# Layer-0 product tiles split between the Vector and GpSimd engines via VECTOR_TILES

A Trainium2 kernel in raw Bass, reviewed for correctness before it was run.

## The reference

~~~python
import numpy as np
import jax
import jax.numpy as jnp
def _softmax(x, axis=-1):
    return jax.nn.softmax(x, axis=axis)
def _gelu(x):
    return jax.nn.gelu(x, approximate=True)
def _silu(x):
    return jax.nn.silu(x)
def _sigmoid(x):
    return jax.nn.sigmoid(x)
def _layernorm(x, axis=-1, eps=1e-05):
    m = jnp.mean(x, axis=axis, keepdims=True)
    v = jnp.var(x, axis=axis, keepdims=True)
    return (x - m) / jnp.sqrt(v + eps)
def _scatter_add(tgt, idx, src, axis=0):
    return tgt.at[idx].add(src)
def _segment_sum(src, seg, n):
    return jax.ops.segment_sum(src, seg, n)
kernel_name = 'mk_dlrm_tower_d1_rec_r8_2c91ea'
def setup_inputs(seed: int=0):
    np.random.seed(seed)
    _w = jnp.asarray
    def _rec_inputs():
        import jax
        import jax.numpy as jnp
        _tk = jax.random.key(seed)
        dense_ctx = jax.random.normal(jax.random.fold_in(_tk, 190), (1024, 16), jnp.float32)
        ids = jnp.stack([jax.random.randint(jax.random.fold_in(_tk, 200 + f), (1024,), 0, v, jnp.int32) for f, v in enumerate([1250, 125000, 1000, 125000, 1000, 12500, 1250, 1000, 1000, 125000, 1000, 1000, 1250, 125000, 1000, 12500, 125000, 1000, 1250, 125000, 12500, 1000, 1250, 12500, 12500, 125000, 1000, 1000, 1000, 1250, 12500, 12500])], axis=1)
        tbl_0 = 0.05 * jax.random.normal(jax.random.fold_in(_tk, 500 + 0), (1250, 16), jnp.float32)
        tbl_1 = 0.05 * jax.random.normal(jax.random.fold_in(_tk, 500 + 1), (125000, 16), jnp.float32)
        tbl_2 = 0.05 * jax.random.normal(jax.random.fold_in(_tk, 500 + 2), (1000, 16), jnp.float32)
        tbl_3 = 0.05 * jax.random.normal(jax.random.fold_in(_tk, 500 + 3), (125000, 16), jnp.float32)
        tbl_4 = 0.05 * jax.random.normal(jax.random.fold_in(_tk, 500 + 4), (1000, 16), jnp.float32)
        tbl_5 = 0.05 * jax.random.normal(jax.random.fold_in(_tk, 500 + 5), (12500, 16), jnp.float32)
        tbl_6 = 0.05 * jax.random.normal(jax.random.fold_in(_tk, 500 + 6), (1250, 16), jnp.float32)
        tbl_7 = 0.05 * jax.random.normal(jax.random.fold_in(_tk, 500 + 7), (1000, 16), jnp.float32)
        tbl_8 = 0.05 * jax.random.normal(jax.random.fold_in(_tk, 500 + 8), (1000, 16), jnp.float32)
        tbl_9 = 0.05 * jax.random.normal(jax.random.fold_in(_tk, 500 + 9), (125000, 16), jnp.float32)
        tbl_10 = 0.05 * jax.random.normal(jax.random.fold_in(_tk, 500 + 10), (1000, 16), jnp.float32)
        tbl_11 = 0.05 * jax.random.normal(jax.random.fold_in(_tk, 500 + 11), (1000, 16), jnp.float32)
        tbl_12 = 0.05 * jax.random.normal(jax.random.fold_in(_tk, 500 + 12), (1250, 16), jnp.float32)
        tbl_13 = 0.05 * jax.random.normal(jax.random.fold_in(_tk, 500 + 13), (125000, 16), jnp.float32)
        tbl_14 = 0.05 * jax.random.normal(jax.random.fold_in(_tk, 500 + 14), (1000, 16), jnp.float32)
        tbl_15 = 0.05 * jax.random.normal(jax.random.fold_in(_tk, 500 + 15), (12500, 16), jnp.float32)
        tbl_16 = 0.05 * jax.random.normal(jax.random.fold_in(_tk, 500 + 16), (125000, 16), jnp.float32)
        tbl_17 = 0.05 * jax.random.normal(jax.random.fold_in(_tk, 500 + 17), (1000, 16), jnp.float32)
        tbl_18 = 0.05 * jax.random.normal(jax.random.fold_in(_tk, 500 + 18), (1250, 16), jnp.float32)
        tbl_19 = 0.05 * jax.random.normal(jax.random.fold_in(_tk, 500 + 19), (125000, 16), jnp.float32)
        tbl_20 = 0.05 * jax.random.normal(jax.random.fold_in(_tk, 500 + 20), (12500, 16), jnp.float32)
        tbl_21 = 0.05 * jax.random.normal(jax.random.fold_in(_tk, 500 + 21), (1000, 16), jnp.float32)
        tbl_22 = 0.05 * jax.random.normal(jax.random.fold_in(_tk, 500 + 22), (1250, 16), jnp.float32)
        tbl_23 = 0.05 * jax.random.normal(jax.random.fold_in(_tk, 500 + 23), (12500, 16), jnp.float32)
        tbl_24 = 0.05 * jax.random.normal(jax.random.fold_in(_tk, 500 + 24), (12500, 16), jnp.float32)
        tbl_25 = 0.05 * jax.random.normal(jax.random.fold_in(_tk, 500 + 25), (125000, 16), jnp.float32)
        tbl_26 = 0.05 * jax.random.normal(jax.random.fold_in(_tk, 500 + 26), (1000, 16), jnp.float32)
        tbl_27 = 0.05 * jax.random.normal(jax.random.fold_in(_tk, 500 + 27), (1000, 16), jnp.float32)
        tbl_28 = 0.05 * jax.random.normal(jax.random.fold_in(_tk, 500 + 28), (1000, 16), jnp.float32)
        tbl_29 = 0.05 * jax.random.normal(jax.random.fold_in(_tk, 500 + 29), (1250, 16), jnp.float32)
        tbl_30 = 0.05 * jax.random.normal(jax.random.fold_in(_tk, 500 + 30), (12500, 16), jnp.float32)
        tbl_31 = 0.05 * jax.random.normal(jax.random.fold_in(_tk, 500 + 31), (12500, 16), jnp.float32)
        _rk = jax.random.fold_in(_tk, 7)
        W_top1 = 0.0693375 * jax.random.normal(jax.random.fold_in(_tk, 801), (208, 512), jnp.float32)
        W_top2 = 0.0441942 * jax.random.normal(jax.random.fold_in(_tk, 802), (512, 256), jnp.float32)
        W_top3 = 0.0625 * jax.random.normal(jax.random.fold_in(_tk, 803), (256, 1), jnp.float32)
        b_top1 = jnp.zeros((512,), jnp.float32)
        b_top2 = jnp.zeros((256,), jnp.float32)
        return (dense_ctx, ids, tbl_0, tbl_1, tbl_2, tbl_3, tbl_4, tbl_5, tbl_6, tbl_7, tbl_8, tbl_9, tbl_10, tbl_11, tbl_12, tbl_13, tbl_14, tbl_15, tbl_16, tbl_17, tbl_18, tbl_19, tbl_20, tbl_21, tbl_22, tbl_23, tbl_24, tbl_25, tbl_26, tbl_27, tbl_28, tbl_29, tbl_30, tbl_31, W_top1, b_top1, W_top2, b_top2, W_top3)
    dense_ctx, ids, tbl_0, tbl_1, tbl_2, tbl_3, tbl_4, tbl_5, tbl_6, tbl_7, tbl_8, tbl_9, tbl_10, tbl_11, tbl_12, tbl_13, tbl_14, tbl_15, tbl_16, tbl_17, tbl_18, tbl_19, tbl_20, tbl_21, tbl_22, tbl_23, tbl_24, tbl_25, tbl_26, tbl_27, tbl_28, tbl_29, tbl_30, tbl_31, W_top1, b_top1, W_top2, b_top2, W_top3 = _rec_inputs()
    def _L0_rec_setup():
        import jax, jax.numpy as jnp
        import numpy as np
        B, M, D = (2048, 32, 16)
        LAYERS = [64, 64, 64]
        key = jax.random.key(seed)
        ks = jax.random.split(key, 4)
        inp = {'embeddings': jax.random.normal(ks[0], (B, M, D), dtype=jnp.float32)}
        hk_1 = M
        for i, hk in enumerate(LAYERS):
            scale = (2.0 / (M * hk_1 + hk)) ** 0.5
            inp[f'W{i}'] = jax.random.normal(ks[i + 1], (M, hk_1, hk), dtype=jnp.float32) * scale
            hk_1 = hk
        return inp
    _L0_rec_all = _L0_rec_setup()
    _L0_rec_in = {k: v for k, v in _L0_rec_all.items() if k in ('W0', 'W1', 'W2')}
    del _L0_rec_all
    return {'dense_ctx': dense_ctx, 'ids': ids, 'tbl_0': tbl_0, 'tbl_1': tbl_1, 'tbl_2': tbl_2, 'tbl_3': tbl_3, 'tbl_4': tbl_4, 'tbl_5': tbl_5, 'tbl_6': tbl_6, 'tbl_7': tbl_7, 'tbl_8': tbl_8, 'tbl_9': tbl_9, 'tbl_10': tbl_10, 'tbl_11': tbl_11, 'tbl_12': tbl_12, 'tbl_13': tbl_13, 'tbl_14': tbl_14, 'tbl_15': tbl_15, 'tbl_16': tbl_16, 'tbl_17': tbl_17, 'tbl_18': tbl_18, 'tbl_19': tbl_19, 'tbl_20': tbl_20, 'tbl_21': tbl_21, 'tbl_22': tbl_22, 'tbl_23': tbl_23, 'tbl_24': tbl_24, 'tbl_25': tbl_25, 'tbl_26': tbl_26, 'tbl_27': tbl_27, 'tbl_28': tbl_28, 'tbl_29': tbl_29, 'tbl_30': tbl_30, 'tbl_31': tbl_31, 'W_top1': W_top1, 'b_top1': b_top1, 'W_top2': W_top2, 'b_top2': b_top2, 'W_top3': W_top3, 'L0_rec_W0': _L0_rec_in['W0'], 'L0_rec_W1': _L0_rec_in['W1'], 'L0_rec_W2': _L0_rec_in['W2']}
def reference(dense_ctx, ids, tbl_0, tbl_1, tbl_2, tbl_3, tbl_4, tbl_5, tbl_6, tbl_7, tbl_8, tbl_9, tbl_10, tbl_11, tbl_12, tbl_13, tbl_14, tbl_15, tbl_16, tbl_17, tbl_18, tbl_19, tbl_20, tbl_21, tbl_22, tbl_23, tbl_24, tbl_25, tbl_26, tbl_27, tbl_28, tbl_29, tbl_30, tbl_31, W_top1, b_top1, W_top2, b_top2, W_top3, L0_rec_W0, L0_rec_W1, L0_rec_W2):
    import jax
    import jax.numpy as jnp
    def _L0_rec_ref(embeddings, W0, W1, W2):
        import jax, jax.numpy as jnp
        import numpy as np
        B, M, D = (2048, 32, 16)
        LAYERS = [64, 64, 64]
        x0 = embeddings
        xk = x0
        outs = []
        for W in (W0, W1, W2):
            xk = jax.nn.relu(jnp.einsum('bmd,bhd,mhk->bkd', x0, xk, W))
            outs.append(jnp.sum(xk, axis=2))
        return jnp.concatenate(outs, axis=1)
    e = jnp.stack([tbl_0[ids[:, 0]], tbl_1[ids[:, 1]], tbl_2[ids[:, 2]], tbl_3[ids[:, 3]], tbl_4[ids[:, 4]], tbl_5[ids[:, 5]], tbl_6[ids[:, 6]], tbl_7[ids[:, 7]], tbl_8[ids[:, 8]], tbl_9[ids[:, 9]], tbl_10[ids[:, 10]], tbl_11[ids[:, 11]], tbl_12[ids[:, 12]], tbl_13[ids[:, 13]], tbl_14[ids[:, 14]], tbl_15[ids[:, 15]], tbl_16[ids[:, 16]], tbl_17[ids[:, 17]], tbl_18[ids[:, 18]], tbl_19[ids[:, 19]], tbl_20[ids[:, 20]], tbl_21[ids[:, 21]], tbl_22[ids[:, 22]], tbl_23[ids[:, 23]], tbl_24[ids[:, 24]], tbl_25[ids[:, 25]], tbl_26[ids[:, 26]], tbl_27[ids[:, 27]], tbl_28[ids[:, 28]], tbl_29[ids[:, 29]], tbl_30[ids[:, 30]], tbl_31[ids[:, 31]]], axis=1)
    z = _L0_rec_ref(e, L0_rec_W0, L0_rec_W1, L0_rec_W2)
    z = z.reshape(z.shape[0], -1)
    h = jnp.concatenate([z, dense_ctx], axis=1)
    h = jnp.maximum(h @ W_top1 + b_top1, 0.0)
    h = jnp.maximum(h @ W_top2 + b_top2, 0.0)
    y = h @ W_top3
    return y
_drawn_inputs = setup_inputs
def setup_inputs(seed=0):
    import zlib
    import numpy as np
    out = dict(_drawn_inputs(seed))
    spreads = {'b_top1': (0.0, 2.0), 'b_top2': (0.0, 0.8)}
    factors = {'tbl_0': 8.0,
     'tbl_1': 8.0,
     'tbl_2': 8.0,
     'tbl_3': 8.0,
     'tbl_4': 8.0,
     'tbl_5': 8.0,
     'tbl_6': 8.0,
     'tbl_7': 8.0,
     'tbl_8': 8.0,
     'tbl_9': 8.0,
     'tbl_10': 8.0,
     'tbl_11': 8.0,
     'tbl_12': 8.0,
     'tbl_13': 8.0,
     'tbl_14': 8.0,
     'tbl_15': 8.0,
     'tbl_16': 8.0,
     'tbl_17': 8.0,
     'tbl_18': 8.0,
     'tbl_19': 8.0,
     'tbl_20': 8.0,
     'tbl_21': 8.0,
     'tbl_22': 8.0,
     'tbl_23': 8.0,
     'tbl_24': 8.0,
     'tbl_25': 8.0,
     'tbl_26': 8.0,
     'tbl_27': 8.0,
     'tbl_28': 8.0,
     'tbl_29': 8.0,
     'tbl_30': 8.0,
     'tbl_31': 8.0,
     'L0_rec_W0': 3.688,
     'L0_rec_W1': 8.0,
     'L0_rec_W2': 8.0,
     'dense_ctx': 7.483}
    for name, (base, spread) in spreads.items():
        noise = np.random.default_rng([zlib.crc32(name.encode()), seed]).standard_normal(out[name].shape)
        drawn = base * np.exp(spread * noise) if base else spread * noise
        out[name] = jnp.asarray(drawn.astype(out[name].dtype))
    for name, factor in factors.items():
        out[name] = (out[name] * factor).astype(out[name].dtype)
    return out
~~~

## The kernel before

This version passed the check below.

~~~python
import concourse.bass as bass
from concourse import mybir
from contextlib import ExitStack
LAYER0_TILES = (0, 1, 2, 3, 4)
LAYER0_MATES = ((0, 16, 0), (16, 16, 67), (32, 16, 78), (48, 32, 11), (80, 16, 60), (96, 16, 67), (112, 16, 124))
VECTOR_TILES = {}
def cin_tower_kernel(nc, dense_t, ids, tables, w_top1, b_top1, w_top2, b_top2, w_top3,
                     w0_in, w0_swapped_in, w1_in, w2_in, y_out):
    fp32, i32 = mybir.dt.float32, mybir.dt.int32
    ALU, ACT = mybir.AluOpType, mybir.ActivationFunctionType
    P = 128
    BATCH, FIELDS = ids.shape
    EMB = tables[0].shape[1]
    HID = w1_in.shape[2]
    CTX = dense_t.shape[0]
    TOP1, TOP2 = w_top1.shape[1], w_top2.shape[1]
    BT = P
    TILES = BATCH // BT
    PAR = 2
    PERIODS = TILES * PAR
    HALF = 512
    N = 2 * HALF
    DH = HALF // BT
    QUAD = P // FIELDS
    ROWS = FIELDS * HID // P
    PAIRS = ROWS // 2
    L0 = len(LAYER0_TILES)
    RING0 = 4
    GROUPS = [(0, 4, 3), (4, 4, 2), (8, 2, 1), (10, 2, 1), (12, 2, 1), (14, 2, 1)]
    FIRST_SLOT = [sum(c * d for _, c, d in GROUPS[:g]) for g in range(len(GROUPS) + 1)]
    LISTS = 3
    AHEAD = 3
    RING = 3
    STEPS = 2 * ROWS
    L2_AT = ROWS
    NEXT_AT = ROWS - 2 * AHEAD
    YV = 96
    COPIES = P + ROWS
    FIELDS_AT = {(0, 18): 2}
    SUM0 = {}
    def at(step):
        return step // STEPS, step % STEPS
    for k, s in enumerate((4, 6, 8, 9, 9)):
        SUM0.setdefault((0, s), []).append((k, 1))
    for k, s in enumerate((34, 34, 36, 38, 39)):
        SUM0.setdefault(at(s), []).append((k, 2))
    for q in range(3, PERIODS):
        FIELDS_AT[q - 2, 2] = q
        for k, s in enumerate((33, 33, 33, 36, 36)):
            SUM0.setdefault(at((q - 2) * STEPS + s), []).append((k, q))
    TOWER = [(0, 2), (2, 2), (4, 2), (6, 1), (7, 1)]
    TOWER_AT = {(5, 8): (0, 0), (6, 8): (0, 1), (7, 8): (0, 2), (8, 8): (0, 3),
                (9, 8): (1, 0), (10, 8): (1, 1), (11, 8): (1, 2), (12, 8): (1, 3),
                (13, 8): (2, 0), (14, 8): (2, 1), (14, 14): (2, 2), (14, 20): (2, 3),
                (14, 26): (3, 0), (15, 2): (3, 1), (15, 6): (3, 2), (15, 10): (3, 3)}
    STAGES = 4
    def on_vector(q, k):
        return q < 2 or k in VECTOR_TILES
    def made_before(q, k, vector):
        return sum(on_vector(a, b) == vector for a in range(q + 1) for b in range(L0) if (a, b) < (q, k))
    def base(p):
        return AHEAD + 2 * PAIRS * p
    def pair_no(p, layer, u):
        if layer == 2:
            return base(p) + PAIRS + u - (AHEAD if p == PERIODS - 1 else 0)
        if u >= AHEAD:
            return base(p) + u - AHEAD
        return u if p == 0 else base(p - 1) + PAIRS - AHEAD + u
    def slot(q, t):
        g = max(g for g, group in enumerate(GROUPS) if group[0] <= t)
        first, count, depth = GROUPS[g]
        return FIRST_SLOT[g] + q % depth * count + t - first
    def landed(q, g):
        return q - 1 if g == 0 else q
    def wait_for(eng, sem, value):
        if value > 0:
            eng.wait_ge(sem, value)
    with ExitStack() as ctx:
        def sb(name, shape, dt=fp32):
            return ctx.enter_context(nc.sbuf_tensor(name, shape, dt))
        def ps(name, shape):
            return ctx.enter_context(nc.psum_tensor(name, shape, fp32))
        def sem(name):
            return ctx.enter_context(nc.semaphore(name))
        w0 = sb("w0", [P, L0, HID])
        w1 = sb("w1", [P, ROWS, HID])
        w2 = sb("w2", [P, ROWS, HID])
        t1a = sb("t1a", [P, TOP1])
        t1b = sb("t1b", [HID + CTX, TOP1])
        t2 = sb("t2", [P, TOP1 // P, TOP2])
        t3 = sb("t3", [P, TOP2 // P])
        b1 = sb("b1", [P, TOP1 // P])
        b2 = sb("b2", [P, TOP2 // P])
        ident = sb("ident", [P, P])
        idx = sb("idx", [P, TILES, FIELDS], i32)
        emb = [sb(f"emb{n}", [P, FIELDS * EMB]) for n in range(2)]
        rows = sb("rows", [P, FIRST_SLOT[-1], N])
        mates = sb("mates", [P, N])
        prod0 = sb("prod0", [P, RING0, N])
        prod = sb("prod", [P, RING, 2, N])
        zin12 = [sb(f"zin12{n}", [P, N]) for n in range(2)]
        zin3_field = sb("zin3_field", [HID + FIELDS, N])
        zin3, field = zin3_field[0:HID, :], zin3_field[HID:HID + FIELDS, :]
        adds = sb("adds", [P, HALF])
        half12 = sb("half12", [P, BT])
        half3 = sb("half3", [HID, BT])
        za = sb("za", [P, BATCH])
        zb_yv = sb("zb_yv", [P, BATCH])
        zb, yv = zb_yv[0:HID + CTX, :], zb_yv[YV:YV + 1, :]
        h1 = sb("h1", [P, TOP1 // P, 2 * BT])
        h2 = sb("h2", [P, TOP2 // P, 2 * BT])
        w0_swapped = h1[:, :, :].rearrange("p m b -> p (m b)")[:, 0:L0 * HID].rearrange("p (t k) -> p t k", k=HID)
        x = [ps(f"x{n}", [P, N]) for n in "ab"]
        acc = [ps(f"acc{n}", [P, HALF]) for n in "ab"]
        acc0 = ps("acc0", [P, HALF])
        spread = ps("spread", [P, HALF])
        tower = spread
        field_dram = nc.dram_tensor("field_dram", [LISTS, COPIES, N], fp32, kind="Internal").ap()
        s_w0, s_w0sum, s_w12 = sem("s_w0"), sem("s_w0sum"), sem("s_w12")
        s_top, s_idx, s_ctx = sem("s_top"), sem("s_idx"), sem("s_ctx")
        s_ident0, s_ident = sem("s_ident0"), sem("s_ident")
        s_gather = [sem(f"s_gather{n}") for n in range(2)]
        s_turned, s_field, s_listed = sem("s_turned"), sem("s_field"), sem("s_listed")
        s_mates = sem("s_mates")
        s_rows = [sem(f"s_rows{g}") for g in range(len(GROUPS))]
        s_first = [sem(f"s_first{t}") for t in range(2)]
        s_prod0v, s_prod0p = sem("s_prod0v"), sem("s_prod0p")
        s_prod, s_used = sem("s_prod"), sem("s_used")
        s_l0 = sem("s_l0")
        s_x1, s_x2 = sem("s_x1"), sem("s_x2")
        s_z1, s_z2, s_z3 = sem("s_z1"), sem("s_z2"), sem("s_z3")
        s_add12, s_add3 = sem("s_add12"), sem("s_add3")
        s_za, s_zb, s_last = sem("s_za"), sem("s_zb"), sem("s_last")
        s_tower, s_act, s_y = sem("s_tower"), sem("s_act"), sem("s_y")
        def tower_cols(g):
            first, count = TOWER[g]
            return slice(first * BT, (first + count) * BT)
        block = ctx.enter_context(nc.Block())
        @block.sync
        def _(sp):
            def list_fields(q):
                sp.wait_ge(s_field, q + 1)
                if q >= LISTS:
                    sp.wait_ge(s_prod, pair_no(q - LISTS, 1, PAIRS - 1) + 1)
                for start, count, m in ((0, 4, 0), (HID, 4, ROWS), (P, 1, 0)):
                    to = bass.AP(field_dram.tensor, (q % LISTS * COPIES + start) * N, [[N, ROWS], [ROWS * N, count], [1, N]])
                    part = bass.AP(zin3_field[:, :].tensor, (HID + m) * N, [[N, ROWS], [0, count], [1, N]])
                    sp.dma_start(to, part).then_inc(s_listed, 16)
                sp.wait_ge(s_listed, (q + 1) * 48)
            def mates_in(q):
                wait_for(sp, s_prod0v, made_before(q, 0, True))
                wait_for(sp, s_prod0p, made_before(q, 0, False))
                for first, count, copy in LAYER0_MATES:
                    sp.dma_start(mates[first:first + count, :],
                                 field_dram[q % LISTS, copy:copy + count, :]).then_inc(s_mates, 16)
            def spread_rows(q, t, count, done):
                part = bass.AP(field_dram.tensor, (q % LISTS * COPIES + t) * N, [[N, P], [1, count * N]])
                to = slot(q, t)
                sp.dma_start(rows[:, to:to + count, :], part).then_inc(done, 16)
            def rows_in(q, g):
                t, count, depth = GROUPS[g]
                if q >= depth:
                    sp.wait_ge(s_prod, pair_no(q - depth, 2, (t + count) // 2 - 1) + 1)
                wait_for(sp, s_rows[g], landed(q, g) * 16)
                spread_rows(q, t, count, s_rows[g])
            sp.dma_start(idx[:, :, :], ids.rearrange("(i b) f -> b i f", b=BT)).then_inc(s_idx, 16)
            sp.dma_start(w0[:, :, :], w0_in).then_inc(s_w0, 16)
            sp.dma_start(w0_swapped, w0_swapped_in).then_inc(s_w0, 16)
            for w, w_in in ((w1, w1_in), (w2, w2_in)):
                sp.dma_start(w[:, :, :], w_in).then_inc(s_w12, 16)
            sp.dma_start(t1a[:, :], w_top1[0:P, :]).then_inc(s_top, 16)
            sp.dma_start(t1b[:, :], w_top1[P:, :]).then_inc(s_top, 16)
            sp.dma_start(t2[:, :, :], w_top2.rearrange("(t p) n -> p t n", p=P)).then_inc(s_top, 16)
            sp.dma_start(t3[:, :], w_top3.rearrange("(t p) o -> p (t o)", p=P),
                         allow_slow_non_contiguous=True).then_inc(s_top, 16)
            sp.dma_start(b1[:, :], b_top1.rearrange("(t p) -> p t", p=P),
                         allow_slow_non_contiguous=True).then_inc(s_top, 16)
            sp.dma_start(b2[:, :], b_top2.rearrange("(t p) -> p t", p=P),
                         allow_slow_non_contiguous=True).then_inc(s_top, 16)
            sp.dma_start(zb[HID:HID + CTX, :], dense_t).then_inc(s_ctx, 16)
            list_fields(0)
            mates_in(0)
            for h in range(2):
                spread_rows(0, 2 * h, 2, s_first[h])
            rows_in(0, 1)
            list_fields(1)
            mates_in(1)
            rows_in(1, 0)
            rows_in(0, 2)
            rows_in(1, 1)
            for g in range(3, len(GROUPS)):
                rows_in(0, g)
            stored = 0
            def store(g):
                sp.wait_ge(s_act, (g + 1) * STAGES)
                sp.dma_start(y_out[tower_cols(g), :].rearrange("b o -> o b"), yv[:, tower_cols(g)]).then_inc(s_y, 16)
            for p in range(PERIODS):
                if p + 2 < PERIODS:
                    list_fields(p + 2)
                    mates_in(p + 2)
                    rows_in(p + 2, 0)
                    rows_in(p + 2, 1)
                if p + 1 < PERIODS:
                    for g in range(2, len(GROUPS)):
                        rows_in(p + 1, g)
                if p in (8, 12, 14):
                    store(stored)
                    stored += 1
            for g in range(stored, len(TOWER)):
                store(g)
            sp.wait_ge(s_y, len(TOWER) * 16)
        @block.gpsimd
        def _(pool):
            nc.gpsimd.memset(ident[:, :], 0.0).then_inc(s_ident0, 1)
            pool.wait_ge(s_ident0, 1)
            nc.gpsimd.affine_select(out=ident[:, :], in_=ident[:, :], compare_op=ALU.not_equal, fill=1.0,
                                    base=0, pattern=[[-1, P]], channel_multiplier=1).then_inc(s_ident, 1)
            def gather(i, fields):
                wait_for(pool, s_turned, (i - 1) * PAR)
                for f in fields:
                    pool.indirect_dma_start(
                        out=emb[i % 2][:, f * EMB:(f + 1) * EMB], out_offset=None, in_=tables[f],
                        in_offset=bass.IndirectOffsetOnAxis(ap=idx[:, i, f:f + 1], axis=0)
                    ).then_inc(s_gather[i % 2], 16)
            def product0(q, k):
                t = LAYER0_TILES[k]
                if k == 0:
                    pool.drain()
                    pool.wait_ge(s_mates, (q + 1) * len(LAYER0_MATES) * 16)
                if t in (0, 4):
                    pool.wait_ge(s_rows[t // 4], (landed(q, t // 4) + 1) * 16)
                wait_for(pool, s_l0, q * L0 + k - RING0 + 1)
                nc.gpsimd.tensor_tensor(prod0[:, (q * L0 + k) % RING0, :], rows[:, slot(q, t), :], mates[:, :],
                                        ALU.mult).then_inc(s_prod0p, 1)
            def sum_d(p, z, tmp, half, out, add, done):
                Q = HALF // 2
                n = (p // 2) * 5 + 2 * (p % 2)
                nc.gpsimd.tensor_tensor(tmp[:, 0:HALF], z[:, 0:HALF], z[:, HALF:N], ALU.add).then_inc(add, 1)
                pool.wait_ge(add, n + 1)
                nc.gpsimd.tensor_tensor(tmp[:, 0:Q], tmp[:, 0:Q], tmp[:, Q:HALF], ALU.add).then_inc(add, 1)
                pool.wait_ge(add, n + 2)
                a, b = tmp[:, 0:BT], tmp[:, BT:Q]
                if p % 2 == 0:
                    nc.gpsimd.tensor_tensor(half[:, :], a, b, ALU.add).then_inc(done, 1)
                else:
                    nc.gpsimd.tensor_tensor(tmp[:, 0:BT], a, b, ALU.add).then_inc(add, 1)
                    pool.wait_ge(add, n + 3)
                    pool.wait_ge(done, p)
                    i = p // 2
                    nc.gpsimd.tensor_tensor(out[:, i * BT:(i + 1) * BT], tmp[:, 0:BT], half[:, :],
                                            ALU.add).then_inc(done, 1)
            def sum12(p):
                pool.drain()
                pool.wait_ge(s_z1, p + 1)
                pool.wait_ge(s_z2, p + 1)
                wait_for(pool, s_za, p)
                sum_d(p, zin12[p % 2][:, :], adds, half12, za, s_add12, s_za)
            def sum3(p):
                pool.drain()
                pool.wait_ge(s_z3, p + 1)
                wait_for(pool, s_zb, p)
                sum_d(p, zin3[:, :], adds[0:HID, :], half3, zb[0:HID, :], s_add3, s_zb)
            pool.wait_ge(s_idx, 16)
            gather(0, range(FIELDS))
            gather(1, range(FIELDS))
            for p in range(PERIODS):
                i = p // 2 + 2
                if p > 0:
                    sum3(p - 1)
                if i < TILES:
                    gather(i, range((p % 2) * FIELDS // 2, (p % 2 + 1) * FIELDS // 2))
                made = [k for k in range(L0) if p + 2 < PERIODS and not on_vector(p + 2, k)]
                for k in made[:RING0]:
                    product0(p + 2, k)
                sum12(p)
                for k in made[RING0:]:
                    product0(p + 2, k)
        @block.vector
        def _(dve):
            dve.wait_ge(s_w0, 32)
            nc.vector.tensor_tensor(w0[:, :, :], w0[:, :, :], w0_swapped, ALU.add).then_inc(s_w0sum, 1)
            def product0(q, k):
                t = LAYER0_TILES[k]
                if k == min(k for k in range(L0) if on_vector(q, k)):
                    dve.wait_ge(s_mates, (q + 1) * len(LAYER0_MATES) * 16)
                if q == 0 and t < 4:
                    dve.wait_ge(s_first[t // 2], 16)
                else:
                    dve.wait_ge(s_rows[t // 4], (landed(q, t // 4) + 1) * 16)
                wait_for(dve, s_l0, q * L0 + k - RING0 + 1)
                nc.vector.tensor_tensor(prod0[:, (q * L0 + k) % RING0, :], rows[:, slot(q, t), :], mates[:, :],
                                        ALU.mult).then_inc(s_prod0v, 1)
            def outer(p, layer, u):
                n = pair_no(p, layer, u)
                t = 2 * u
                if layer == 1:
                    if p == 0 and t < GROUPS[0][1]:
                        dve.wait_ge(s_first[u], 16)
                    else:
                        for g, (start, _, _) in enumerate(GROUPS):
                            if t == start:
                                dve.wait_ge(s_rows[g], (landed(p, g) + 1) * 16)
                if u == 0:
                    if layer == 1:
                        dve.wait_ge(s_x1, p + 1)
                    else:
                        dve.wait_ge(s_x2, p + 1)
                wait_for(dve, s_used, n - RING + 1)
                at = slot(p, t)
                xs = x[p % PAR][:, :].rearrange("q (o n) -> q o n", o=1).to_broadcast([P, 2, N])
                nc.vector.tensor_tensor(prod[:, n % RING, :, :], rows[:, at:at + 2, :], xs, ALU.mult).then_inc(s_prod, 1)
            for k in range(L0):
                product0(0, k)
            for u in range(AHEAD):
                outer(0, 1, u)
            for p in range(PERIODS):
                for u in range(AHEAD, PAIRS):
                    outer(p, 1, u)
                    if p == 0:
                        product0(1, u - AHEAD)
                if p + 1 < PERIODS:
                    for u in range(AHEAD):
                        outer(p + 1, 1, u)
                for u in range(PAIRS):
                    outer(p, 2, u)
                    for k in VECTOR_TILES:
                        if p + 2 < PERIODS and u == VECTOR_TILES[k]:
                            product0(p + 2, k)
            dve.wait_ge(s_z3, PERIODS)
            nc.vector.tensor_reduce(prod0[0:HID, 0, 0:BT], zin3[:, :].rearrange("k (d b) -> k b d", b=BT),
                                    mybir.AxisListType.X, ALU.add).then_inc(s_last, 1)
            dve.wait_ge(s_last, 1)
            dve.wait_ge(s_zb, PERIODS - 1)
            nc.vector.tensor_tensor(zb[0:HID, BATCH - BT:BATCH], prod0[0:HID, 0, 0:BT], half3[:, :], ALU.add).then_inc(s_zb, 1)
        @block.tensor
        def _(pe):
            def turn_fields(q, towers):
                wait_for(pe, s_field, q)
                wait_for(pe, s_act, towers)
                i = q // PAR
                if q % PAR == 0:
                    pe.wait_ge(s_gather[i % 2], (i // 2 + 1) * FIELDS * 16)
                by_d = emb[i % 2][:, :].rearrange("b (m d) -> b d m", d=EMB)
                for d in range(2 * DH):
                    part = slice(d % QUAD * FIELDS, (d % QUAD + 1) * FIELDS)
                    mm = nc.tensor.matmul(spread[part, d // QUAD * BT:(d // QUAD + 1) * BT],
                                          by_d[:, (q % PAR) * 2 * DH + d, :], ident[:, :], start=True, stop=True)
                mm.then_inc(s_turned, 1)
            def contract(to, w, operand, first, last):
                for c in range(2):
                    mm = nc.tensor.matmul(to[c * HID:(c + 1) * HID, :], w, operand[:, c * HALF:(c + 1) * HALF],
                                          start=first, stop=last)
                return mm
            def layer0(k, q):
                if on_vector(q, k):
                    pe.wait_ge(s_prod0v, made_before(q, k, True) + 1)
                else:
                    pe.wait_ge(s_prod0p, made_before(q, k, False) + 1)
                if k == 0:
                    wait_for(pe, s_z1, q)
                contract(acc0, w0[:, k, :], prod0[:, (q * L0 + k) % RING0, :], k == 0, k == L0 - 1).then_inc(s_l0, 1)
            def outer(p, layer, u, half):
                n = pair_no(p, layer, u)
                t = 2 * u + half
                if half == 0:
                    pe.wait_ge(s_prod, n + 1)
                if t == 0:
                    if layer == 1:
                        wait_for(pe, s_z3, p - 1)
                    else:
                        pe.wait_ge(s_z2, p + 1)
                mm = contract(acc[p % PAR], (w1 if layer == 1 else w2)[:, t, :], prod[:, n % RING, half, :],
                              t == 0, t == ROWS - 1)
                if half == 1:
                    mm.then_inc(s_used, 1)
            def tower_step(g, stage, fields):
                first, count = TOWER[g]
                width = count * BT
                cols = tower_cols(g)
                wait_for(pe, s_act, g * STAGES + stage)
                pe.wait_ge(s_field, fields)
                if stage == 0:
                    pe.wait_ge(s_za, (first + count) * PAR)
                    pe.wait_ge(s_zb, (first + count) * PAR)
                if stage < 2:
                    for j in range(2):
                        m = slice((2 * stage + j) * P, (2 * stage + j + 1) * P)
                        to = tower[:, j * width:(j + 1) * width]
                        nc.tensor.matmul(to, t1a[:, m], za[:, cols], start=True, stop=False)
                        mm = nc.tensor.matmul(to, t1b[:, m], zb[:, cols], start=False, stop=True)
                if stage == 2:
                    for j in range(TOP2 // P):
                        for k in range(TOP1 // P):
                            mm = nc.tensor.matmul(tower[:, j * width:(j + 1) * width], t2[:, k, j * P:(j + 1) * P],
                                                  h1[:, k, 0:width], start=(k == 0), stop=(k == TOP1 // P - 1))
                if stage == 3:
                    for k in range(TOP2 // P):
                        mm = nc.tensor.matmul(tower[0:1, 0:width], t3[:, k:k + 1], h2[:, k, 0:width],
                                              start=(k == 0), stop=(k == TOP2 // P - 1))
                mm.then_inc(s_tower, 1)
            pe.wait_ge(s_ident, 1)
            turn_fields(0, 0)
            turn_fields(1, 0)
            pe.wait_ge(s_w0sum, 1)
            for k in range(L0):
                layer0(k, 0)
            pe.wait_ge(s_w12, 32)
            pe.wait_ge(s_top, 6 * 16)
            pe.wait_ge(s_ctx, 16)
            for u in range(AHEAD):
                for half in range(2):
                    outer(0, 1, u, half)
            towers, turned = 0, 2
            for p in range(PERIODS):
                for s in range(STEPS):
                    if s < NEXT_AT:
                        outer(p, 1, AHEAD + s // 2, s % 2)
                    elif s < L2_AT:
                        if p + 1 < PERIODS:
                            outer(p + 1, 1, (s - NEXT_AT) // 2, s % 2)
                    else:
                        outer(p, 2, (s - L2_AT) // 2, s % 2)
                    if (p, s) in FIELDS_AT:
                        turn_fields(FIELDS_AT[p, s], towers)
                        turned += 1
                    for k, q in SUM0.get((p, s), []):
                        layer0(k, q)
                    if (p, s) in TOWER_AT:
                        g, stage = TOWER_AT[p, s]
                        tower_step(g, stage, turned)
                        towers += 1
            for stage in range(STAGES):
                tower_step(len(TOWER) - 1, stage, turned)
        @block.scalar
        def _(act):
            def fields_out(q):
                act.wait_ge(s_turned, q + 1)
                wait_for(act, s_listed, q * 48)
                by_d = field[:, :].rearrange("m (g d b) -> m g d b", d=QUAD, b=BT)
                turned = spread[:, 0:2 * BT].rearrange("q (g b) -> q g b", b=BT)
                for d in range(QUAD):
                    last = nc.scalar.activation(by_d[:, :, d, :], turned[d * FIELDS:(d + 1) * FIELDS, :, :], ACT.Copy)
                last.then_inc(s_field, 1)
            def relu_twice(to, src, done):
                for c in range(2):
                    for h in range(2):
                        last = nc.scalar.activation(to[h * HID:(h + 1) * HID, c * HALF:(c + 1) * HALF],
                                                    src[c * HID:(c + 1) * HID, :], ACT.Relu)
                last.then_inc(done, 1)
            def relu_once(to, src, done):
                for c in range(2):
                    last = nc.scalar.activation(to[:, c * HALF:(c + 1) * HALF], src[c * HID:(c + 1) * HID, :], ACT.Relu)
                last.then_inc(done, 1)
            def relu1(q):
                act.wait_ge(s_l0, (q + 1) * L0)
                if q >= PAR:
                    act.wait_ge(s_prod, pair_no(q - PAR, 2, PAIRS - 1) + 1)
                    act.wait_ge(s_za, q - 1)
                relu_twice(x[q % PAR], acc0, s_x1)
                relu_once(zin12[q % PAR][0:HID, :], acc0, s_z1)
            def relu2(p):
                act.wait_ge(s_used, pair_no(p, 1, PAIRS - 1) + 1)
                relu_twice(x[p % PAR], acc[p % PAR], s_x2)
                relu_once(zin12[p % PAR][HID:P, :], acc[p % PAR], s_z2)
            def relu3(p):
                act.wait_ge(s_used, pair_no(p, 2, PAIRS - 1) + 1)
                wait_for(act, s_zb, p)
                relu_once(zin3, acc[p % PAR], s_z3)
            def tower_step(g, stage):
                width = TOWER[g][1] * BT
                act.wait_ge(s_tower, g * STAGES + stage + 1)
                if stage < 2:
                    for j in range(2):
                        m = 2 * stage + j
                        done = nc.scalar.activation(h1[:, m, 0:width], tower[:, j * width:(j + 1) * width], ACT.Relu,
                                                    bias=b1[:, m:m + 1])
                if stage == 2:
                    for j in range(TOP2 // P):
                        done = nc.scalar.activation(h2[:, j, 0:width], tower[:, j * width:(j + 1) * width], ACT.Relu,
                                                    bias=b2[:, j:j + 1])
                if stage == 3:
                    done = nc.scalar.activation(yv[:, tower_cols(g)], tower[0:1, 0:width], ACT.Copy)
                done.then_inc(s_act, 1)
            fields_out(0)
            fields_out(1)
            relu1(0)
            act.wait_ge(s_top, 6 * 16)
            for p in range(PERIODS):
                for s in range(STEPS):
                    if s == 0 and p > 0:
                        relu3(p - 1)
                    if s == NEXT_AT:
                        relu2(p)
                    if (p, s) in FIELDS_AT:
                        fields_out(FIELDS_AT[p, s])
                    for k, q in SUM0.get((p, s), []):
                        if k == L0 - 1:
                            relu1(q)
                    if (p, s) in TOWER_AT:
                        tower_step(*TOWER_AT[p, s])
            relu3(PERIODS - 1)
            for stage in range(STAGES):
                tower_step(len(TOWER) - 1, stage)
def kernel(**inputs):
    import numpy as np
    import concourse.bacc as bacc
    from concourse.bass_utils import run_bass_kernel_spmd
    nc = bacc.Bacc("TRN2", target_bir_lowering=False, num_devices=1)
    given = dict(inputs)
    given["dense_t"] = np.asarray(given.pop("dense_ctx")).T
    p, t = np.arange(128)[:, None], np.arange(16)[None, :]
    m, h = (p + t) % 16 + 16 * ((p + t) // 64 % 2), p % 64 + 0 * t
    for name in ("L0_rec_W1", "L0_rec_W2"):
        given[name] = np.asarray(given[name])[m, h]
    mate = np.concatenate([np.arange(copy, copy + count) for _, count, copy in LAYER0_MATES])
    mate = mate % 16 + 16 * (mate // 64 % 2)
    w0 = np.asarray(given.pop("L0_rec_W0"))
    given["w0"], given["w0_swapped"] = np.zeros((2, 128, len(LAYER0_TILES), w0.shape[2]), w0.dtype)
    seen = set()
    for k, tile in enumerate(LAYER0_TILES):
        for q in range(128):
            a, b = mate[q], m[q, tile]
            if (a, b) not in seen:
                given["w0"][q, k] = w0[a, b]
                if a != b:
                    given["w0_swapped"][q, k] = w0[b, a]
                seen |= {(a, b), (b, a)}
    assert len(seen) == w0.shape[0] * w0.shape[1]
    arrays, aps = {}, {}
    for name, value in given.items():
        a = np.ascontiguousarray(value)
        arrays[f"in_{name}"] = a
        aps[name] = nc.dram_tensor(f"in_{name}", a.shape, mybir.dt.from_np(a.dtype), kind="ExternalInput").ap()
    batch, fields = inputs["ids"].shape
    y = nc.dram_tensor("out_y", (batch, 1), mybir.dt.float32, kind="ExternalOutput").ap()
    cin_tower_kernel(nc, aps["dense_t"], aps["ids"], [aps[f"tbl_{f}"] for f in range(fields)],
                     aps["W_top1"], aps["b_top1"], aps["W_top2"], aps["b_top2"], aps["W_top3"],
                     aps["w0"], aps["w0_swapped"], aps["L0_rec_W1"], aps["L0_rec_W2"], y)
    return run_bass_kernel_spmd(nc, [arrays], core_ids=[0]).results[0]["out_y"]
~~~

## The change

GpSimd carries the embedding gathers, the sums over d and, from period 2 on, all five layer-0 products per period. The change gives layer-0 tile 0 of every later period to VectorE, which issues it after the second layer-2 pair two periods ahead. GpSimd keeps tiles 1 to 4. The existing `on_vector` and `made_before` helpers recompute the semaphore targets, so PE and SP wait on the right engine for each tile.

~~~diff
--- before.py
+++ after.py
@@ -2,9 +2,9 @@
 from concourse import mybir
 from contextlib import ExitStack
 LAYER0_TILES = (0, 1, 2, 3, 4)
 LAYER0_MATES = ((0, 16, 0), (16, 16, 67), (32, 16, 78), (48, 32, 11), (80, 16, 60), (96, 16, 67), (112, 16, 124))
-VECTOR_TILES = {}
+VECTOR_TILES = {0: 1}
 def cin_tower_kernel(nc, dense_t, ids, tables, w_top1, b_top1, w_top2, b_top2, w_top3,
                      w0_in, w0_swapped_in, w1_in, w2_in, y_out):
     fp32, i32 = mybir.dt.float32, mybir.dt.int32
     ALU, ACT = mybir.AluOpType, mybir.ActivationFunctionType
~~~

## The check

The check is the build for the chip, then a run in the instruction-level simulator with its race detector on. The run must end, and the outputs must be finite and agree with the reference within bounds. The ways it can end:

A. it passes
B. a data race: two accesses to the same memory (SBUF, PSUM or DRAM) that nothing orders, a PSUM bank conflict among them
C. a semaphore race: a wait that different increments can meet, or an increment or clear that is not ordered with a wait and can change what the wait sees
D. deadlock or hang: instructions wait on each other for ever, whether the build finds the cycle, the simulator stops, or the run times out
E. NaN or inf turns up in an output or on the way
F. wrong values: finite, but they differ from the reference by more than the check allows
G. a read of memory that was never written or still holds another tile's data, or an access out of bounds
H. the build refuses the kernel: no space, an operand or instruction that the hardware rules do not allow, or a check of the builder such as low-precision accumulation
I. the chip stops the program with an error

## The review, before the run

With `VECTOR_TILES = {0: 1}`, `on_vector(q, 0)` is true for every q. For q ≥ 2, VectorE makes k = 0 and GpSimd makes `made = [1, 2, 3, 4]`.

**Inputs of the GpSimd products (highest risk).** GpSimd's `product0` waits for the mates only under `if k == 0:`, with `pool.wait_ge(s_mates, (q + 1) * len(LAYER0_MATES) * 16)`. It waits for rows only under `if t in (0, 4):`. It no longer runs k = 0, so it never waits on `s_mates`, and tiles 1, 2 and 3 never wait on `s_rows[0]`. VectorE's version does wait, through `k == min(...)`, but that orders VectorE only.

The remaining wait is `wait_for(pool, s_l0, q * L0 + k - RING0 + 1)`. For q = 2 and k = 1, 2, 3 it asks for 8, 9 and 10. Those are layer-0 matmuls of q = 1, finished at steps 8 and 9 of period 0. They say nothing about q = 2's data. Only k = 4 asks for 11, which implies `layer0(0, 2)`, hence VectorE's product and its `s_mates` wait.

`list_fields(2)` needs `s_field` ≥ 3, which comes from `FIELDS_AT[(0, 18)]`. The mates and `rows_in(2, 0)` follow that. GpSimd may therefore read `rows[:, 9, :]` (`slot(2, 1) = 2*4+1`) and `mates` before, during or after those DMAs.

The opposite direction is open too. `mates_in(2)` waits for `s_prod0v` ≥ 10 and `s_prod0p` ≥ 0, so it does not wait for these three GpSimd reads. `rows_in(2, 0)` has q < depth and waits only for `s_rows[0]` ≥ 16.

In later periods, `sum3(p-1)` waits on `s_z3` ≥ p, which covers work of period p-1 and not mates(p+2). The gathers may hide the gap in time, but they order nothing.

**Consequence in values.** If GpSimd arrives before step 18, slot 9 has never been written, so the product is NaN. This depends on how long 80 gathers take to issue. The missing order does not depend on it.

**Deadlock.** VectorE stops after `outer(p, 2, 1)` for mates(p+2).
- PE's turn at (0, 18), or at (p, 2) later, needs only pairs VectorE has already made.
- SP issues `mates_in` and `rows_in(p+2, 0)` before `rows_in(p+2, 1)`, which needs pair (p, 2, 3).
- `made[:RING0]` now holds all four tiles, so k = 4 precedes `sum12(p)` and waits for `layer0(0, p+2)` at about (p+1, 1). That matmul needs `s_z1` ≥ p+2, hence `sum12(p-1)`, which is earlier in GpSimd order.
- `relu1(p+2)` needs `sum12(p)` only after all of layer 0.
- The tower waits at (5,8), (9,8), (13,8) and (14,26) need sums that are done by then.

No cycle was found.

**Counts.** `s_prod0v` is 10 after q = 1, then one per q. `s_prod0p` gains four per q. `layer0` and `mates_in` use the same `made_before`, so the targets match.

**prod0 ring.** Both engines wait for the matmul four tiles back (`s_l0`), so overwriting is safe across the engines.

**Reuse of mates.** `mates_in(q)` waits for every product of q-1 on both engines, which is safe.

**PSUM.** `acc0`, `spread` and `acc` have the same writers, readers and waits as before. GpSimd does not touch PSUM.

**Operands and numerics.** VectorE runs the same fp32 `tensor_tensor` that it already runs for q < 2. Shapes, weights and layout are unchanged.

**GpSimd drain.** The `pool.drain()` before k = 0 is gone, but the products read nothing that an earlier GpSimd compute instruction wrote.

The place that deserves the least trust is GpSimd's `product0` for k = 1 to 3. It reads `mates` and `rows` with no wait on the DMAs that fill them. The simulator would most likely report unordered DMA and GpSimd accesses. An early NaN or an unwritten read is the alternative symptom.

Chances: A 3%, B 74%, C 2%, D 4%, E 8%, F 2%, G 6%, H 1%, I 0%.

Forecast: B.

## The result

The version read memory that it had not written, or went out of bounds.

~~~text
RuntimeError: Attempt to read data for sbuf tensor rows (id: 19) accessed memory that's uninitialized
~~~

## The repair

A later version passed the same check. Against the failing version:

~~~diff
--- before.py
+++ after.py
@@ -224,10 +224,11 @@
                     ).then_inc(s_gather[i % 2], 16)
             def product0(q, k):
                 t = LAYER0_TILES[k]
-                if k == 0:
+                first = k == min(k for k in range(L0) if not on_vector(q, k))
+                if first:
                     pool.drain()
                     pool.wait_ge(s_mates, (q + 1) * len(LAYER0_MATES) * 16)
-                if t in (0, 4):
+                if first or t == 4:
                     pool.wait_ge(s_rows[t // 4], (landed(q, t // 4) + 1) * 16)
                 wait_for(pool, s_l0, q * L0 + k - RING0 + 1)
                 nc.gpsimd.tensor_tensor(prod0[:, (q * L0 + k) % RING0, :], rows[:, slot(q, t), :], mates[:, :],
~~~

## Why

The change moves layer-0 tile 0 of every period q ≥ 2 to VectorE. For those periods GpSimd's list becomes `made = [1, 2, 3, 4]`. GpSimd's `product0` still ties its waits to tile 0: the mates wait sits under `if k == 0:` and the first rows wait under `if t in (0, 4):`. Neither runs for tiles 1, 2 and 3. VectorE's `product0` waits for its own tile, but that does not hold back GpSimd's tiles 1, 2 and 3.

**How the message comes about.** Take the first GpSimd product, q = 2, k = 1, in the trip p = 0.
- Its only remaining wait is `wait_for(pool, s_l0, q * L0 + k - RING0 + 1)`, which is 10 + 1 - 4 + 1 = 8.
- PE raises `s_l0` to 8 with the third layer-0 tile of q = 1, placed at step 8 of period 0.
- It reads `rows[:, slot(2, 1), :]`, and `slot(2, 1)` is 2·4 + 1 = 9.
- Slots 8 to 11 are first written by `rows_in(2, 0)`. SP issues it after `list_fields(2)`, which waits for `s_field` ≥ 3. That needs the field turn at `(0, 18)`, ten steps after the gate opens.
- The DRAM list and the mates are also issued before the rows DMA.

If GpSimd gets through its gathers before that DMA has filled the slot, it can read a slot that nothing has written. The run stops with the message about `rows`.

The operand `mates` cannot give this message here. `s_l0` ≥ 8 implies VectorE products of q = 1, which waited for the mates of q = 1. So `mates` is already written, though it may hold the wrong period.

Tile 4 was not exposed in this way. It kept its `s_rows[1]` wait, and its `s_l0` target of 11 implies VectorE's tile 0 of q = 2, which waited for the mates.

**The repair.** `first = k == min(k for k in range(L0) if not on_vector(q, k))` names the first tile that GpSimd really makes, here k = 1.
- `if first or t == 4:` restores the rows wait. For q = 2 it asks `s_rows[0]` for (1 + 1)·16 = 32. `rows_in(1, 0)` and `rows_in(2, 0)` give 16 each, so 32 means that slots 8 to 11 have landed. One DMA fills all four tiles, and tiles 2 and 3 follow in GpSimd's order. This line removes the reported read.
- `if first:` restores the mates wait, 3·7·16 = 336 for q = 2. It closes a second hole that the run did not reach: multiplying by mates of q = 1, or by mates being overwritten.
- The same `if` brings back `pool.drain()`. Nothing shown makes it necessary for this fault, since these products read only what DMAs wrote.

The waits also close the reverse direction. GpSimd's products of q now come after their DMAs. `mates_in(q + 1)` already waits for all of them through `made_before`. The repair is therefore a cure: it adds the missing order and does not hide the read.

**What is not settled.** The message names the tensor, not the slot, partition or instruction. That it was tile 1 of q = 2 is deduced from the code. Whether the race detector would have reported the same accesses, had the rows landed in time, is not shown. Neither wait was run alone.

## On a chip

Yes, by the code: with no wait on the DMAs, GpSimd would multiply whatever bytes lie in `rows` and `mates` when it arrives, such as old contents of slot 9 and the mates of q = 1, and the wrong product would pass through `acc0` into the output. The harm depends on timing: if the DMAs landed first, the result would be right. The Trainium skill's DMA page gives the full completion count as what shows that data has landed; no chip run is shown.

## The review in hindsight

The review named the cause: GpSimd's `product0` for k = 1 to 3 reads with no wait on the DMAs. It also named slot 9 and the gap between steps 8 and 18. It chose B and gave G 6%.

The step that went wrong is "If GpSimd arrives before step 18, slot 9 has never been written, so the product is NaN." This assumed that the read would be carried out and its NaN passed on. The run refused the read itself. The review's closing lines did list an unwritten read as an alternative symptom.

The review then left the arrival open ("This depends on how long 80 gathers take to issue") and put its weight on a race report. It had noted that the mates and `rows_in(2, 0)` follow the turn at step 18, but its sentence on values closed the window at step 18. The write also had to wait for the DRAM list, and SP issued seven mates DMAs ahead of the rows DMA. That widened the time in which the slot was still untouched, and was a reason to give G more than 6%.

It singled out slot 9 as never written, but did not say that `mates` had already been written. `s_l0` ≥ 8 shows that `mates` had been written for q = 1, while slot 9 had no writer before `rows_in(2, 0)`. Carrying "never written" through to a refused read would have pointed at G. The code alone did not fix GpSimd's arrival time, so certainty was not available.

## What to carry to other kernels

When work is moved between engines, look for waits guarded by a fixed index such as `k == 0` and ask whether the engine still runs that index. A wait made by the other engine does not by itself order this one. For each unguarded read, find the first writer of the exact slot: if there is none earlier, a simulator that tracks written memory can stop at the read before any race or NaN is reported.
